# A change to a kernel

A Trainium2 kernel in Tile for eight cores. Each change is traced through the code before it is run; then its result is given, and at the end why.

## The inputs

From the reference program:

~~~python
kernel_name = 'mk_adj_ffn_d2_adj_r2_a0d0bd'
~~~

The reference program's inputs, by name, type and shape, before any split over the cores:

~~~text
x: bfloat16 [5000, 128]
adj: bfloat16 [5000, 5000]
L0_gnn_h0: bfloat16 [5000, 128]
L0_gnn_y: bfloat16 [5000, 16]
L0_ffn_Wr: bfloat16 [128, 8]
L0_ffn_W1s: bfloat16 [128, 512]
L0_ffn_b1s: bfloat16 [512]
L0_ffn_W2s: bfloat16 [512, 128]
L0_ffn_b2s: bfloat16 [128]
L0_ffn_W1p: bfloat16 [8, 128, 512]
L0_ffn_b1p: bfloat16 [8, 512]
L0_ffn_W2p: bfloat16 [8, 512, 128]
L0_ffn_b2p: bfloat16 [8, 128]
L1_gnn_weight: bfloat16 [257, 128]
L1_gnn_bias: bfloat16 [128]
L1_ffn_gate_w: bfloat16 [128, 8]
L1_ffn_gate_b: bfloat16 [8]
L1_ffn_W1: bfloat16 [8, 128, 256]
L1_ffn_b1: bfloat16 [8, 256]
L1_ffn_W2: bfloat16 [8, 256, 128]
L1_ffn_b2: bfloat16 [8, 128]
~~~

## The kernel

This version passes the check below.

~~~python
import concourse.bass as bass
from concourse import mybir
from concourse.masks import make_identity
ACT = mybir.ActivationFunctionType
ALU = mybir.AluOpType
AX = mybir.AxisListType
BF = mybir.dt.bfloat16
F32 = mybir.dt.float32
U32 = mybir.dt.uint32
HF = mybir.dt.float16
P = 125
T = 5
R = 8
NT = P * T
D = 128
FS = 512
H1 = 256
E = 8
WC = FS + FS // R + H1
GROUPS = ((0, 3), (3, 5))
ON_ACT = (1, 3)
def input_shard_spec():
    X = ("core_a", "core_b", "hbm")
    return {
        "x": (X, None),
        "L0_gnn_h0": (X, None),
        "L0_ffn_W1s": (None, X),
        "L0_ffn_b1s": (X,),
        "L0_ffn_W1p": (X, None, None),
        "L0_ffn_b1p": (X, None),
        "L1_ffn_W1": (X, None, None),
        "L1_ffn_b1": (X, None),
    }
def kernel(tc, ins, outs):
    nc = tc.nc
    out = outs[0]
    adj = ins["adj"]
    y = ins["L0_gnn_y"]
    C = y.shape[1]
    PS = bass.MemoryType.PSUM
    with tc.tile_pool(name="c", bufs=1) as cp, \
         tc.tile_pool(name="w", bufs=2) as wp, \
         tc.tile_pool(name="ps", bufs=2, space=PS) as pp:
        def sb(shape, dt, name, tag=None):
            return cp.tile(shape, dt, name=name, tag=tag or name)
        def psA(shape, dt, name):
            return pp.tile(shape, dt, name=name, tag="A")
        def psM(shape, dt, name):
            return pp.tile(shape, dt, name=name, tag="M", bufs=3)
        def psD(shape, dt, name):
            return pp.tile(shape, dt, name=name, tag="DG", bufs=1)
        NOSYNC = mybir.DependencyInfo(mybir.DependencyClass.NoSync, mybir.DependencyReason.DATA)
        SYNC = mybir.DependencyInfo(mybir.DependencyClass.Sync, mybir.DependencyReason.DATA)
        pe = [None]
        def mm(*a, **k):
            pe[0] = nc.tensor.matmul(*a, **k)
            return pe[0]
        def tr(*a, **k):
            pe[0] = nc.tensor.transpose(*a, **k)
            return pe[0]
        def after(inst, first, info=NOSYNC):
            tc.add_manual_dep(inst.ins, first.ins.name, info, reason="issue order")
        xj = sb([P, T, D], BF, "xj")
        nc.sync.dma_start(out=xj[:], in_=ins["x"].rearrange("(t p) d -> p t d", t=T))
        yl = sb([P, R * T, C], BF, "yl")
        yv = y.rearrange("(k p) c -> p k c", p=P)
        nc.sync.dma_start(out=yl[:, :16], in_=yv[:, :16])
        pid = nc.sync.partition_id()
        row0 = nc.sync.snap(pid * NT)
        ylo = sb([P, T, C], BF, "ylo")
        for ta, tb in GROUPS:
            nc.sync.dma_start(out=ylo[:, ta:tb], in_=y[bass.ds(row0 + ta * P, (tb - ta) * P), :]
                              .rearrange("(p t) c -> p t c", t=tb - ta))
        def load_rows(gi, r):
            ta, tb = GROUPS[gi]
            rc = wp.tile([P, 3, NT], BF, name="rc", tag="rc", bufs=8)
            d = nc.sync.dma_start(out=rc[:, :tb - ta], in_=adj[bass.ds(row0 + ta * P, (tb - ta) * P), r * NT:(r + 1) * NT]
                                  .rearrange("(p t) j -> p t j", t=tb - ta))
            return rc, d
        lead = [max(0, 256 - (tb - ta) * P) for ta, tb in GROUPS]
        def load_cols(gi, r):
            ta, tb = GROUPS[gi]
            n = (tb - ta) * P + lead[gi]
            bc = wp.tile([P, 3, NT], BF, name="bc", tag="rc", bufs=8)
            bc = bc.rearrange("p a b -> p (a b)")[:, :T * n].rearrange("p (t i) -> p t i", t=T)
            lo = ta * P - lead[gi]
            d = nc.sync.dma_start(out=bc, in_=adj[r * NT:(r + 1) * NT, bass.ds(row0 + lo, n)]
                                  .rearrange("(t p) i -> p t i", t=T))
            return bc, d
        queue = [("r", g, r) for g in range(len(GROUPS)) for r in range(R)] + [("c", g, r) for g in range(len(GROUPS)) for r in range(R)]
        big = {}
        def pump(upto):
            while queue and len(big) < upto:
                q = queue.pop(0)
                big[q] = load_rows(*q[1:]) if q[0] == "r" else load_cols(*q[1:])
        pump(2)
        ident = sb([128, 128], BF, "ident")
        make_identity(nc, ident[:])
        ident16 = sb([128, 128], HF, "ident16")
        nc.vector.tensor_copy(ident16[:], ident[:])
        ident32 = sb([128, 128], F32, "ident32")
        nc.vector.tensor_copy(ident32[:], ident[:])
        rowsel = sb([128, 8], F32, "rowsel")
        nc.vector.tensor_reduce(rowsel[:], ident.rearrange("p (s c) -> p s c", c=16), AX.X, ALU.add)
        zero = sb([128, 512], BF, "zero")
        nc.gpsimd.memset(zero[:], 0.0)
        onec = sb([P, 128], BF, "onec")
        nc.vector.memset(onec[:], 1.0)
        cen = sb([128, 128], BF, "cen")
        nc.vector.tensor_scalar(cen[:], ident[:], -1.0 / D, None, ALU.add)
        onesr = sb([1, 128], BF, "onesr")
        nc.vector.memset(onesr[:], 1.0 / D)
        phalf = sb([P, T], F32, "phalf")
        nc.gpsimd.memset(phalf[:], -0.5)
        gel = sb([1, P], BF, "gel")
        nc.scalar.activation(gel[:], onec[:1, :P], ACT.Gelu)
        iota8 = sb([P, E], F32, "iota8")
        nc.gpsimd.iota(iota8[:], pattern=[[1, E]], base=0, channel_multiplier=0,
                       allow_small_or_imprecise_dtypes=True)
        def ln_stats(src, k, nm):
            st = wp.tile([P, T, 6], F32, name="st" + nm, tag="st")
            mv = wp.tile([P, T, 2], F32, name="mv" + nm, tag="mv")
            for t in range(k):
                nc.vector.bn_stats(st[:, t, :], src[:, t, :])
                nc.vector.bn_aggr(mv[:, t, :], st[:, t, :])
            rs = wp.tile([P, T, 1], F32, name="rs" + nm, tag="rs")
            ve = wp.tile([P, T], F32, name="ve" + nm, tag="ve")
            nc.vector.tensor_scalar(ve[:, :k], mv[:, :k, 1], 1e-5, None, ALU.add)
            nc.gpsimd.tensor_tensor(rs[:, :k, 0], ve[:, :k], phalf[:, :k], ALU.pow)
            return mv, rs
        XA = D + 1
        xa0 = sb([P, T, XA], HF, "xa0")
        nc.gpsimd.memset(xa0[:, :, D:XA], 1.0)
        mv, rs = ln_stats(xj, T, "0")
        for t in range(T):
            xa_last = nc.vector.tensor_scalar(xa0[:, t, :D], xj[:, t, :], mv[:, t, 0:1], rs[:, t, 0:1],
                                    ALU.subtract, ALU.mult)
        warm = psM([128, 512], F32, "warm")
        for i in range(14):
            mm(warm[:, :512], zero[:, :128], zero[:], start=True, stop=True)
        xall = sb([P, R, T * XA], HF, "xall", tag="xall")
        with tc.collective(replica_groups=[list(range(R))], shared_outs=[xall[:]], sems=1) as cc:
            (sx,) = cc.sems
            nx = cc.remote_dma_broadcast_einops(xall[:], xa0.rearrange("p t d -> p (t d)"), remote_sem=sx,
                                                repeat="R p f -> S p R f")
            cc.wait_inc(sx, nx, acquire=[xall[:]])
        ypo = sb([P, T, 8, C], BF, "ypo")
        nc.vector.tensor_copy(ypo[:], ylo[:].unsqueeze(2).to_broadcast([P, T, 8, C]))
        yps = psA([128, T, P + 3], BF, "yps")
        for q in range(T):
            tr(yps[:, q, :P], ypo[:, q].rearrange("p a c -> p (a c)"), ident[:P, :P])
        yTo = sb([128, NT], BF, "yTo")
        nc.vector.tensor_copy(yTo.rearrange("c (t p) -> c t p", t=T), yps[:, :, :P])
        yr = sb([128, 8, NT], BF, "yr")
        def make_yr(gi):
            a, b = GROUPS[gi][0] * P, GROUPS[gi][1] * P
            for s8 in range(8):
                nc.vector.tensor_scalar(yr[:, s8, a:b], yTo[:, a:b], rowsel[:, s8:s8 + 1], None, ALU.mult)
        make_yr(0)
        yT = sb([128, T, P], BF, "yT")
        def make_yT(a, b):
            yps = psA([128, T, P + 3], BF, "yps")
            for q in range(a, b):
                tr(yps[:, q, :P], yl.rearrange("p k c -> p (k c)")[:, q * 128:(q + 1) * 128],
                                    ident[:P, :P])
            nc.scalar.activation(yT[:, a:b], yps[:, a:b, :P], ACT.Copy)
        make_yT(0, 2)
        wown = sb([128, WC], HF, "wown")
        wr32 = sb([128, 2 * E], F32, "wr32")
        wall = sb([128, R, WC], HF, "wall")
        wsh = sb([128, 4, R, FS // R // 4], HF, "wsh")
        wshf = wsh.rearrange("d c r f -> d (c r f)")
        def prepare_w1():
            for lo, hi, parts in ((0, FS, ((0, FS, 4),)), (FS, WC, ((FS, FS + 64, 4), (FS + 64, WC, 2)))):
                wps = psM([128, 512], F32, "wps")
                mm(wps[:, :hi - lo], cen[:], wq[:, lo:hi], start=True, stop=False)
                mm(wps[:, :hi - lo], onesr[:], bq[:, lo:hi], start=False, stop=True)
                for a, b, c in parts:
                    nc.scalar.activation(wown[:, a:b].rearrange("d (c f) -> d c f", c=c),
                                         wps[:, a - lo:b - lo].rearrange("d (f c) -> d c f", c=c), ACT.Copy)
            with tc.collective(replica_groups=[list(range(R))], shared_outs=[wall[:]], sems=1) as cc:
                (sw,) = cc.sems
                nw = cc.remote_dma_broadcast_einops(wall[:], wown[:], remote_sem=sw, repeat="R p f -> S p R f")
                cc.wait_inc(sw, nw, acquire=[wall[:]])
            nc.gpsimd.tensor_copy(wsh[:], wall[:, :, FS:FS + 64].rearrange("d r (c f) -> d c r f", c=4))
        w2p = sb([128, E, 4, D], BF, "w2p")
        w2s = sb([128, 4, D], BF, "w2s")
        b2 = sb([128, D], BF, "b2")
        nc.gpsimd.memset(b2[:], 0.0)
        v2 = sb([128, E, 2, D], BF, "v2")
        b2b = sb([128, D], BF, "b2b")
        nc.gpsimd.memset(b2b[:], 0.0)
        b2h = sb([128, D], HF, "b2h")
        gw = sb([128, 2, D], BF, "gw")
        gwe = sb([P, D], BF, "gwe")
        gb = sb([P, D], BF, "gb")
        xo = sb([P, T, D], BF, "xo")
        h0 = sb([P, T, D], BF, "h0")
        x1 = sb([P, T, D], F32, "x1")
        def load_w2():
            for ta, tb in GROUPS:
                for dst, src in ((xo, "x"), (h0, "L0_gnn_h0")):
                    nc.sync.dma_start(out=dst[:, ta:tb], in_=ins[src][ta * P:tb * P, :]
                                      .rearrange("(p t) d -> p t d", t=tb - ta))
            nc.sync.dma_start(out=w2p[:], in_=ins["L0_ffn_W2p"].rearrange("e (f c) d -> f e c d", c=4))
            nc.sync.dma_start(out=w2s[:], in_=ins["L0_ffn_W2s"].rearrange("(f c) d -> f c d", c=4))
            nc.sync.dma_start(out=b2b[:E, :], in_=ins["L1_ffn_b2"][:, :])
            nc.sync.dma_start(out=b2[:E, :], in_=ins["L0_ffn_b2p"][:, :])
            nc.sync.dma_start(out=b2[E:E + 1, :], in_=ins["L0_ffn_b2s"].rearrange("(o f) -> o f", o=1))
        def late(a):
            for inst in (nc.vector.tensor_copy(wr32[:], wr[:]),
                         nc.vector.tensor_copy(b2h[:], b2b[:]),
                         nc.vector.scalar_tensor_tensor(x1[:], h0[:], 0.1, xo[:], ALU.mult, ALU.add)):
                after(inst, am_inst[0])
        am_inst = [None]
        def load_w3():
            nc.sync.dma_start(out=gw[:], in_=ins["L1_gnn_weight"][0:256, :].rearrange("(a d) o -> d a o", a=2))
            nc.sync.dma_start(out=gwe[:], in_=ins["L1_gnn_weight"][256:257, :].partition_broadcast(P))
            nc.sync.dma_start(out=gb[:], in_=ins["L1_gnn_bias"].rearrange("(o f) -> o f", o=1).partition_broadcast(P))
            nc.sync.dma_start(out=v2[:], in_=ins["L1_ffn_W2"].rearrange("e (f c) d -> f e c d", c=2))
        fillers = []
        def fill(ns):
            while ns > 0 and fillers:
                try:
                    ns -= next(fillers[0])
                except StopIteration:
                    fillers.pop(0)
        def run(gen):
            for gap in gen:
                fill(gap)
        def bank(gi, name):
            tl = pp.tile([P, 512], F32, name=name, tag="S%d" % gi, bufs=1)
            mm(tl[:], zero[:, :P], zero[:], start=True, stop=False, skip_group_check=True)
            return tl
        def load_w1(gate):
            after(nc.sync.dma_start(out=wq[:, :FS], in_=ins["L0_ffn_W1p"][0]), gate, SYNC)
            nc.sync.dma_start(out=wq[:, FS:FS + 64], in_=ins["L0_ffn_W1s"][:, :])
            nc.sync.dma_start(out=wq[:, FS + 64:], in_=ins["L1_ffn_W1"][0])
            nc.sync.dma_start(out=bq[:, :FS], in_=ins["L0_ffn_b1p"][:, :])
            nc.sync.dma_start(out=bq[:, FS:FS + 64], in_=ins["L0_ffn_b1s"].rearrange("(o f) -> o f", o=1))
            nc.sync.dma_start(out=bq[:, FS + 64:], in_=ins["L1_ffn_b1"][:, :])
            nc.sync.dma_start(out=wr[:, :E], in_=ins["L0_ffn_Wr"][:, :])
            nc.sync.dma_start(out=wr[:, E:], in_=ins["L1_ffn_gate_w"][:, :])
            nc.sync.dma_start(out=br[:], in_=ins["L1_ffn_gate_b"].rearrange("(o f) -> o f", o=1).partition_broadcast(P))
        pump(3)
        d = nc.sync.dma_start(out=yl[:, 16:], in_=yv[:, 16:])
        after(d, xa_last, SYNC)
        wq = sb([128, WC], BF, "wq")
        bq = sb([1, WC], BF, "bq")
        wr = sb([128, 2 * E], BF, "wr")
        br = sb([P, E], BF, "br")
        load_w1(xa_last)
        pump(6)
        for i in (3, 4, 5):
            after(big[("r", 0, i)][1], xa_last, SYNC)
        at = sb([P, R * T, NT], BF, "at")
        Sb = {}
        def phase1(gi, hooks):
            ta, tb = GROUPS[gi]
            k = tb - ta
            n = k * P
            kk = 512 // n
            S = Sb[gi] = bank(gi, "S%d" % gi)
            pend = []
            last = [None]
            def drain(keep):
                while len(pend) > keep:
                    js, am = pend.pop(0)
                    for a, j in enumerate(js):
                        for t in range(k):
                            last[0] = mm(S[:, t * XA:(t + 1) * XA], am[:, a * n + t * P:a * n + (t + 1) * P],
                                             xall[:, j // T, (j % T) * XA:(j % T + 1) * XA],
                                             start=False, stop=(j == R * T - 1), skip_group_check=True)
            for i, j0 in enumerate(range(0, R * T, kk)):
                js = list(range(j0, min(j0 + kk, R * T)))
                if j0 in hooks:
                    hooks[j0]()
                pump(gi * R + j0 // T + 6)
                aps = psA([P, kk * k, P + 3], BF, "aps")
                for a, j in enumerate(js):
                    rc = big[("r", gi, j // T)][0]
                    u = j % T
                    for t in range(k):
                        ti = tr(aps[:, a * k + t, :P], rc[:, t, u * P:(u + 1) * P], ident[:P, :P])
                        if last[0] is not None:
                            after(ti, last[0])
                mps = psM([P, 512], F32, "mps")
                for a, j in enumerate(js):
                    mm(mps[:, a * n:(a + 1) * n], yT[:, j // 8, :], yr[:, j % 8, ta * P:tb * P],
                                     start=True, stop=True, skip_group_check=True)
                m = len(js)
                dst = at[:, j0:j0 + m, ta * P:tb * P]
                nc.scalar.activation(dst.rearrange("j a (t p) -> j a t p", p=P),
                                     aps[:, :m * k, :P].rearrange("j (a t) p -> j a t p", t=k), ACT.Copy)
                am = wp.tile([P, 512], BF, name="am", tag="am", bufs=10)
                am_inst[0] = nc.vector.tensor_tensor(am[:, :m * n].rearrange("j (a i) -> j a i", i=n),
                                        mps[:, :m * n].rearrange("j (a i) -> j a i", i=n), dst, ALU.mult)
                pend.append((js, am))
                drain(2 if gi or i >= 12 else 7)
                yield m * k * 200
            drain(0)
            yield 100
        def normed_T(src, k, nm):
            mv, rs = ln_stats(src, k, nm)
            xs = wp.tile([P, 3, D], F32, name="xs" + nm, tag="xs")
            for t in range(k):
                nc.vector.tensor_scalar(xs[:, t, :], src[:, t, :], mv[:, t, 0:1], rs[:, t, 0:1],
                                        ALU.subtract, ALU.mult)
            yield 5000
            tp = psA([128, 512], F32, "tp" + nm)
            for t in range(k):
                tr(tp[:, t * P:(t + 1) * P], xs[:, t, :], ident32[:P, :P])
            n = k * P
            xT = wp.tile([128, 3 * P], HF, name="xT" + nm, tag="xT", bufs=2)
            nc.scalar.activation(xT[:, :n], tp[:, :n], ACT.Copy, bias=1.0)
            xT32 = wp.tile([128, 3 * P], F32, name="xT32" + nm, tag="xT32", bufs=2)
            nc.vector.tensor_copy(xT32[:, :n], tp[:, :n])
            yield 700
            return xT, xT32
        gbf = sb([P, T, 128], HF, "gbf")
        nc.gpsimd.memset(gbf[:], 0.0)
        nc.gpsimd.memset(gbf[:, :, E:E + 1], 1.0)
        def route(xT, k, layer, nm):
            lps = (psD if layer else psA)([P, T, E], F32, "lps" + nm)
            for t in range(k):
                mm(lps[:, t, :], xT[:, t * P:(t + 1) * P], wr32[:, layer * E:(layer + 1) * E],
                                 start=True, stop=True)
            lg = wp.tile([P, T, E], F32, name="lg" + nm, tag="lg")
            if layer == 0:
                nc.vector.tensor_copy(lg[:, :k, :], lps[:, :k, :])
            else:
                nc.vector.tensor_tensor(lg[:, :k, :], lps[:, :k, :], br[:].unsqueeze(1).to_broadcast([P, k, E]), ALU.add)
            mx = wp.tile([P, T, 8], F32, name="mx" + nm, tag="mx")
            ix = wp.tile([P, T, 8], U32, name="ix" + nm, tag="ix")
            w = wp.tile([P, T, 3], F32, name="w" + nm, tag="w")
            ex = wp.tile([P, T, E], F32, name="ex" + nm, tag="ex")
            for t in range(k):
                nc.vector.max(mx[:, t, :], lg[:, t, :])
            if layer == 0:
                nc.vector.tensor_tensor(w[:, :k, 2], mx[:, :k, 0], mx[:, :k, 1], ALU.subtract)
                nc.scalar.activation(w[:, :k, 2], w[:, :k, 2], ACT.Tanh, scale=0.5)
            else:
                nc.vector.tensor_tensor(ex[:, :k, :], lg[:, :k, :], mx[:, :k, 0:1].to_broadcast([P, k, E]), ALU.subtract)
                nc.scalar.activation(ex[:, :k, :], ex[:, :k, :], ACT.Tanh, scale=0.5)
            for t in range(k):
                nc.vector.max_index(ix[:, t, :], mx[:, t, :], lg[:, t, :])
            g = wp.tile([P, T, E], F32, name="g" + nm, tag="g")
            o2 = wp.tile([P, T, E], F32, name="o2" + nm, tag="o2")
            io = iota8[:].unsqueeze(1).to_broadcast([P, k, E])
            nc.vector.tensor_tensor(g[:, :k, :], io, ix[:, :k, 0:1].to_broadcast([P, k, E]), ALU.is_equal)
            nc.vector.tensor_tensor(o2[:, :k, :], io, ix[:, :k, 1:2].to_broadcast([P, k, E]), ALU.is_equal)
            if layer == 0:
                nc.vector.tensor_scalar(w[:, :k, 0], w[:, :k, 2], 0.5, 0.5, ALU.mult, ALU.add)
                nc.vector.tensor_scalar(w[:, :k, 1], w[:, :k, 2], -0.5, 0.5, ALU.mult, ALU.add)
                nc.vector.tensor_tensor(g[:, :k, :], g[:, :k, :], w[:, :k, 0:1].to_broadcast([P, k, E]), ALU.mult)
                nc.vector.tensor_tensor(o2[:, :k, :], o2[:, :k, :], w[:, :k, 1:2].to_broadcast([P, k, E]), ALU.mult)
                nc.vector.tensor_tensor(g[:, :k, :], g[:, :k, :], o2[:, :k, :], ALU.add)
            else:
                nc.vector.tensor_tensor(g[:, :k, :], g[:, :k, :], o2[:, :k, :], ALU.add)
                nc.vector.tensor_scalar(lg[:, :k, :], ex[:, :k, :], -1.0, 1.0, ALU.mult, ALU.add)
                nc.vector.reciprocal(lg[:, :k, :], lg[:, :k, :])
                nc.vector.scalar_tensor_tensor(ex[:, :k, :], ex[:, :k, :], 1.0, lg[:, :k, :], ALU.add, ALU.mult)
                nc.vector.tensor_reduce(w[:, :k, 0], ex[:, :k, :], AX.X, ALU.add)
                nc.vector.tensor_tensor(g[:, :k, :], g[:, :k, :], ex[:, :k, :], ALU.mult)
                nc.vector.reciprocal(w[:, :k, 1], w[:, :k, 0])
                nc.vector.tensor_tensor(g[:, :k, :], g[:, :k, :], w[:, :k, 1:2].to_broadcast([P, k, E]), ALU.mult)
            return g
        def gates_T(g, ta, tb, nm):
            k = tb - ta
            nc.vector.tensor_copy(gbf[:, ta:tb, :E], g[:, :k, :])
            gps = psA([128, T, P + 3], HF, "gps" + nm)
            for t in range(k):
                tr(gps[:, t, :P], gbf[:, ta + t, :], ident16[:P, :P])
            gT = wp.tile([128, T * P], HF, name="gT" + nm, tag="gT", bufs=2)
            nc.vector.tensor_copy(gT[:, :k * P].rearrange("p (t i) -> p t i", i=P), gps[:, :k, :P])
            return gT
        def first(lhs, xT, n, nm):
            per = 512 // n
            h = wp.tile([128, 4 * 375], HF, name="h" + nm, tag="h", bufs=4)
            for i in range(0, 4, per):
                hp = psM([128, 512], F32, "hp" + nm)
                for c in range(per):
                    mm(hp[:, c * n:(c + 1) * n], lhs[i + c], xT[:, :n],
                                     start=True, stop=True, skip_group_check=True)
                nc.scalar.activation(h[:, i * n:(i + per) * n], hp[:, :per * n], ACT.Gelu)
            return h
        def feed0(xT, xT32, ta, k, nm, src, acc, gap):
            n = k * P
            units = [(0, wall[:, 0, :FS], w2p[:, 0]), (-1, wshf, w2s)]
            units += [(e, wall[:, e, :FS], w2p[:, e]) for e in range(1, E)]
            units = [(e, [w[:, c * 128:(c + 1) * 128] for c in range(4)], w2) for e, w, w2 in units]
            hs = [first(units[0][1], xT, n, nm)]
            g = route(xT32, k, 0, nm)
            base = src
            for i, (e, _, w2) in enumerate(units):
                if i + 1 < len(units):
                    hs.append(first(units[i + 1][1], xT, n, nm))
                yield gap
                h = hs.pop(0)
                if i == 1:
                    gT = gates_T(g, ta, ta + k, nm)
                yps = psA([P, 4, D], F32, "yps" + nm)
                for t in range(k):
                    for c in range(4):
                        mm(yps[:, t, :], h[:, c * n + t * P:c * n + (t + 1) * P], w2[:, c, :],
                                         start=(c == 0), stop=(c == 3 and e >= 0))
                    if e < 0:
                        mm(yps[:, t, :], gT[:, t * P:(t + 1) * P], b2[:], start=False, stop=True)
                if e < 0:
                    nc.vector.tensor_tensor(acc, yps[:, :k, :], base, ALU.add)
                else:
                    for t in range(k):
                        nc.vector.scalar_tensor_tensor(acc[:, t, :], yps[:, t, :], g[:, t, e:e + 1],
                                                       base[:, t, :], ALU.mult, ALU.add)
                base = acc
        zall = sb([P, R, T * D], HF, "zall")
        g2 = [zall[:, :, a * D:b * D] for a, b in GROUPS]
        x2 = sb([P, T, D], F32, "x2")
        x2n = sb([P, T, D], HF, "x2n")
        rl = sb([P, T, 2], F32, "rl")
        xqs = {}
        def stage2(gi, cc, gap):
            ta, tb = GROUPS[gi]
            k = tb - ta
            n = k * P
            nm = "a%d" % gi
            sv = Sb[gi][:, :k * XA].rearrange("p (t d) -> p t d", d=XA)
            nc.vector.tensor_scalar(rl[:, ta:tb, 0:1], sv[:, :, D:XA], 1e-12, None, ALU.max)
            nc.vector.reciprocal(rl[:, ta:tb, 1], rl[:, ta:tb, 0])
            nc.vector.tensor_scalar(rl[:, ta:tb, 1], rl[:, ta:tb, 1], 0.9, None, ALU.mult)
            for t in range(k):
                nc.vector.scalar_tensor_tensor(x1[:, ta + t, :], sv[:, t, :D], rl[:, ta + t, 1:2], x1[:, ta + t, :],
                                               ALU.mult, ALU.add)
            xT, xT32 = yield from normed_T(x1[:, ta:tb], k, nm)
            acc = x2[:, ta:tb]
            yield from feed0(xT, xT32, ta, k, nm, x1[:, ta:tb], acc, gap)
            mv, rs = ln_stats(acc, k, "b%d" % gi)
            for t in range(k):
                nc.vector.tensor_scalar(x2n[:, ta + t, :], acc[:, t, :], mv[:, t, 0:1], rs[:, t, 0:1],
                                        ALU.subtract, ALU.mult)
            yield 4000
            tp = psA([128, 4, 128], HF, "tq%d" % gi)
            for t in range(k):
                tr(tp[:, t, :P], x2n[:, ta + t, :], ident16[:P, :P])
            xj2 = sb([128, n], HF, "xj%d" % gi)
            nc.vector.tensor_copy(xj2.rearrange("d (p t) -> d t p", t=k), tp[:, :k, :P])
            xq = sb([128, k, P], HF, "xq%d" % gi)
            nc.scalar.activation(xq[:], tp[:, :k, :P], ACT.Copy)
            yield 700
            zp = psA([P, 4, D], F32, "zp%d" % gi)
            for t in range(k):
                mm(zp[:, t, :], xj2[:, t * P:(t + 1) * P], gw[:, 1, :], start=True, stop=True)
            z = sb([P, k, D], HF, "z%d" % gi)
            nc.scalar.activation(z[:], zp[:, :k, :], ACT.Copy)
            ni = cc.remote_dma_broadcast_einops(g2[gi], z.rearrange("p t d -> p (t d)"),
                                                remote_sem=cc.sems[gi], repeat="R p f -> S p R f")
            cc.wait_inc(cc.sems[gi], ni, acquire=[g2[gi]])
            xqs[gi] = xq
        ne = sb([P, T], F32, "ne")
        sel32 = sb([128, 32], F32, "sel32")
        nc.vector.tensor_reduce(sel32[:], ident.rearrange("p (c b) -> p b c", b=32), AX.X, ALU.add)
        def diagonal(gi):
            ta, tb = GROUPS[gi]
            k = tb - ta
            DG = pp.tile([128, 3, 32], F32, name="DG%d" % gi, tag="DG", bufs=1)
            step = 2 * T
            for j0 in range(0, R * T, step):
                pump((2 + gi) * R + j0 // T + 7)
                prev = pe[0]
                with tc.high_priority():
                    for j in range(j0, j0 + step):
                        bc = big[("c", gi, j // T)][0]
                        bv = bc[:, j % T, lead[gi]:].rearrange("j (p t) -> j t p", t=k)
                        for t in range(k):
                            for c in range(4):
                                a, b = 32 * c, min(32 * c + 32, P)
                                ci = mm(DG[a:b, t, :b - a], at[:, j, (ta + t) * P + a:(ta + t) * P + b], bv[:, t, a:b],
                                        start=(j == 0 and t == 0), stop=(j == R * T - 1), tile_position=(0, a),
                                        skip_group_check=True)
                                after(ci, prev)
                                prev = ci
                yield step * k * 25 + 220
            dgm = wp.tile([P, 3, 32], F32, name="dgm", bufs=1)
            nc.vector.memset(dgm[96:], 0.0)
            for a, b in ((0, 96), (96, P)):
                w = min(32, b - a)
                nc.vector.tensor_tensor(dgm[a:b, :k, :w], DG[a:b, :k, :w],
                                        sel32[a:b, :w].unsqueeze(1).to_broadcast([b - a, k, w]), ALU.mult)
            nc.vector.tensor_reduce(ne[:, ta:tb], dgm[:, :k, :], AX.X, ALU.add)
        Ob = {}
        pe_last = [None]
        def open_O(gi):
            ta, tb = GROUPS[gi]
            O = Ob[gi] = bank(gi, "O%d" % gi)
            for t in range(tb - ta):
                mm(O[:, t * D:(t + 1) * D], xqs[gi][:, t, :], gw[:, 0, :], start=False, stop=False,
                                 skip_group_check=True)
        def neighbours(gz, gi):
            za, zb = GROUPS[gz]
            ta, tb = GROUPS[gi]
            O = Ob[gi]
            for r in range(R):
                for v in range(za, zb):
                    for t in range(tb - ta):
                        pe_last[0] = mm(O[:, t * D:(t + 1) * D], at[:, r * T + v, (ta + t) * P:(ta + t + 1) * P],
                                         g2[gz][:, r, (v - za) * D:(v - za + 1) * D],
                                         start=False, stop=(gz == len(GROUPS) - 1 and r == R - 1 and v == zb - 1),
                                         skip_group_check=True)
                    yield (tb - ta) * 66
        def residual2(gi):
            ta, tb = GROUPS[gi]
            k = tb - ta
            nc.vector.tensor_tensor(x2[:, ta:tb], x2[:, ta:tb], gb[:].unsqueeze(1).to_broadcast([P, k, D]), ALU.add)
            for t in range(ta, tb):
                nc.vector.scalar_tensor_tensor(x2[:, t, :], gwe[:], ne[:, t:t + 1], x2[:, t, :], ALU.mult, ALU.add)
                mm(Ob[gi][:, (t - ta) * D:(t - ta + 1) * D], ident32[:P, :P], x2[:, t, :],
                                 start=False, stop=False, skip_group_check=True)
        oall = sb([P, R, T * D], BF, "oall", tag="xall")
        og = [oall[:, :, a * D:b * D] for a, b in GROUPS]
        x4 = sb([P, T, D], BF, "x4")
        def keep_warm(m):
            wt = psM([128, 512], F32, "wt")
            for _ in range(m):
                after(mm(wt[:], zero[:, :128], zero[:], start=True, stop=True), pe_last[0])
        def transposed(xs, k, xT, xT32, nm):
            n = k * P
            tp = psA([128, 512], F32, "tp" + nm)
            for t in range(k):
                pe_last[0] = tr(tp[:, t * P:(t + 1) * P], xs[:, t, :], ident32[:P, :P])
            nc.vector.tensor_copy(xT32, tp[:, :n])
            nc.scalar.activation(xT, tp[:, :n], ACT.Copy, bias=1.0)
        def stage4(cc):
            Os = [Ob[gi][:, :(b - a) * D].rearrange("p (t d) -> p t d", d=D) for gi, (a, b) in enumerate(GROUPS)]
            xT = sb([128, NT], HF, "xTd", tag="xj")
            xT32 = sb([128, NT], F32, "xT32d", tag="x1")
            acc = sb([P, T, D], F32, "acc", tag="x2")
            st = [ln_stats(Os[gi], b - a, "d%d" % gi) for gi, (a, b) in enumerate(GROUPS)]
            for gi, (ta, tb) in enumerate(GROUPS):
                keep_warm(5 if gi == 0 else 2)
                xs = wp.tile([P, 3, D], F32, name="xsd%d" % gi, tag="xs")
                mv, rs = st[gi]
                for t in range(tb - ta):
                    nc.vector.tensor_scalar(xs[:, t, :], Os[gi][:, t, :], mv[:, t, 0:1], rs[:, t, 0:1],
                                            ALU.subtract, ALU.mult)
                transposed(xs, tb - ta, xT[:, ta * P:tb * P], xT32[:, ta * P:tb * P], "d%d" % gi)
            g = route(xT32, T, 1, "d")
            blocks = [(0, 0), (1, 0), (2, 0), (3, 0), (0, 1), (1, 1), (2, 1), (3, 1)]
            hs = []
            def ahead(m):
                while len(hs) < min(m, len(blocks)):
                    u, gi = blocks[len(hs)]
                    ta, tb = GROUPS[gi]
                    lhs = [wall[:, 2 * u + c // 2, FS + 64 + (c % 2) * 128:FS + 64 + (c % 2) * 128 + 128] for c in range(4)]
                    hs.append(first(lhs, xT[:, ta * P:tb * P], (tb - ta) * P, "d%d%d" % (u, gi)))
            held = []
            def add_held(keep):
                while len(held) > keep:
                    gj, yv = held.pop(0)
                    for t in range(GROUPS[gj][1] - GROUPS[gj][0]):
                        mm(Os[gj][:, t, :], ident16[:P, :P], yv[:, t, :], start=False, stop=True,
                                         skip_group_check=True)
            ahead(2)
            seen = set()
            for i, (u, gi) in enumerate(blocks):
                ta, tb = GROUPS[gi]
                k = tb - ta
                n = k * P
                nm = "d%d%d" % (u, gi)
                ahead(i + 4)
                h = hs[i]
                for b in range(2):
                    e = 2 * u + b
                    on_act = e in ON_ACT
                    yps = (psD if on_act else psA)([P, 4, D], F32, "yps" + nm)
                    for t in range(k):
                        for c in range(2):
                            o = (b * 2 + c) * n + t * P
                            mm(yps[:, t, :], h[:, o:o + P], v2[:, e, c, :], start=(c == 0), stop=(c == 1))
                    if on_act:
                        yv = wp.tile([P, 3, D], HF, name="yv" + nm, tag="yv", bufs=2)
                        for t in range(k):
                            nc.scalar.activation(yv[:, t, :], yps[:, t, :], ACT.Copy, scale=g[:, ta + t, e:e + 1])
                        held.append((gi, yv))
                    else:
                        for t in range(k):
                            if gi not in seen:
                                nc.vector.tensor_scalar(acc[:, ta + t, :], yps[:, t, :], g[:, ta + t, e:e + 1], None, ALU.mult)
                            else:
                                nc.vector.scalar_tensor_tensor(acc[:, ta + t, :], yps[:, t, :], g[:, ta + t, e:e + 1],
                                                               acc[:, ta + t, :], ALU.mult, ALU.add)
                        seen.add(gi)
                    add_held(1)
                if i == 1:
                    gT = gates_T(g, 0, T, "d")
                    for gj, (a, b) in enumerate(GROUPS):
                        for t in range(a, b):
                            mm(Os[gj][:, t - a, :], gT[:, t * P:(t + 1) * P], b2h[:], start=False, stop=False,
                                             skip_group_check=True)
                if u == 3:
                    add_held(0)
                    nc.vector.tensor_tensor(x4[:, ta:tb], Os[gi], acc[:, ta:tb], ALU.add)
                    ni = cc.remote_dma_broadcast_einops(og[gi], x4[:, ta:tb].rearrange("p t d -> p (t d)"),
                                                        remote_sem=cc.sems[gi], repeat="R p f -> S p R f")
                    cc.wait_inc(cc.sems[gi], ni, acquire=[og[gi]])
                    nc.sync.dma_start(out=out.rearrange("(r n) d -> r n d", r=R)[:, ta * P:tb * P, :]
                                      .rearrange("r (p t) d -> p r (t d)", t=k), in_=og[gi])
        run(phase1(0, {13: lambda: make_yT(2, 5), 17: prepare_w1, 25: load_w2, 34: lambda: make_yr(1), 39: lambda: late(0)}))
        with tc.collective(replica_groups=[list(range(R))], shared_outs=[zall[:]], sems=len(GROUPS)) as cc:
            fillers.append(phase1(1, {20: load_w3}))
            run(stage2(0, cc, 600))
            fill(1e9)
            pump(22)
            fillers.append(diagonal(0))
            def mid():
                open_O(0)
                yield 100
                yield from neighbours(0, 0)
                yield from diagonal(1)
            fillers.append(mid())
            run(stage2(1, cc, 600))
        open_O(1)
        run(neighbours(0, 1))
        residual2(0)
        fill(1e9)
        residual2(1)
        run(neighbours(1, 0))
        fillers.append(neighbours(1, 1))
        with tc.collective(replica_groups=[list(range(R))], shared_outs=[oall[:]], sems=len(GROUPS)) as cc:
            fill(1e9)
            stage4(cc)
~~~

## The check

Each version is built for the chip and then run in the instruction-level simulator with its race detector on. The run must end, and the outputs must be finite and agree with the reference within bounds. A version can fail by a data race, a semaphore race, a deadlock, NaN or inf, wrong values, a read of memory that it has not written, or a refusal by the build. The simulator fills memory that was never written with NaN and refuses most reads of bytes that still belong to an earlier tile. Tile gives a tile its slot at its first write; tiles of one tag take their slots in the order in which the code first writes them, while other ready work may be reordered; a deadlock over slots is found when the kernel is built. The race detector takes semaphore waits and drains, with what follows from them, as order. Queue order serves between TensorE's matmuls and transposes, except in the row-tile case below; on another engine it does not order a compute instruction's write after an earlier compute instruction's read, whatever the distance. It also counts as data races, when nothing orders them, two engines on one PSUM bank and 32-partition quadrant, reads included; two matmuls from different row tiles of one tiling mode into one bank and quadrant; and two Pool instructions in which different Q7 cores both read or both write the same 16 partitions, the cores being counted from each operand's start partition. A wait on an engine's compute instruction covers its earlier compute instructions. Most reads of SBUF or PSUM bytes last written under another tensor's name are refused, padding included.

## Change 1, to the kernel above

~~~diff
--- before.py
+++ after.py
@@ -73,7 +73,7 @@
                               .rearrange("(p t) c -> p t c", t=tb - ta))
         def load_rows(gi, r):
             ta, tb = GROUPS[gi]
-            rc = wp.tile([P, 3, NT], BF, name="rc", tag="rc", bufs=8)
+            rc = wp.tile([P, tb - ta, NT], BF, name="rc", tag="rc%d" % gi, bufs=5)
             d = nc.sync.dma_start(out=rc[:, :tb - ta], in_=adj[bass.ds(row0 + ta * P, (tb - ta) * P), r * NT:(r + 1) * NT]
                                   .rearrange("(p t) j -> p t j", t=tb - ta))
             return rc, d
@@ -81,13 +81,16 @@
         def load_cols(gi, r):
             ta, tb = GROUPS[gi]
             n = (tb - ta) * P + lead[gi]
-            bc = wp.tile([P, 3, NT], BF, name="bc", tag="rc", bufs=8)
-            bc = bc.rearrange("p a b -> p (a b)")[:, :T * n].rearrange("p (t i) -> p t i", t=T)
+            bc = wp.tile([P, T, n], BF, name="bc", tag="rc%d" % gi, bufs=5)
             lo = ta * P - lead[gi]
-            d = nc.sync.dma_start(out=bc, in_=adj[r * NT:(r + 1) * NT, bass.ds(row0 + lo, n)]
+            d = nc.sync.dma_start(out=bc[:], in_=adj[r * NT:(r + 1) * NT, bass.ds(row0 + lo, n)]
                                   .rearrange("(t p) i -> p t i", t=T))
             return bc, d
-        queue = [("r", g, r) for g in range(len(GROUPS)) for r in range(R)] + [("c", g, r) for g in range(len(GROUPS)) for r in range(R)]
+        queue = [("r", 0, r) for r in range(R)]
+        queue += [q for r in range(R) for q in (("r", 1, r), ("c", 0, r))] + [("c", 1, r) for r in range(R)]
+        def need(q):
+            while q not in big:
+                pump(len(big) + 1)
         big = {}
         def pump(upto):
             while queue and len(big) < upto:
@@ -250,8 +253,8 @@
         wr = sb([128, 2 * E], BF, "wr")
         br = sb([P, E], BF, "br")
         load_w1(xa_last)
-        pump(6)
-        for i in (3, 4, 5):
+        pump(5)
+        for i in (3, 4):
             after(big[("r", 0, i)][1], xa_last, SYNC)
         at = sb([P, R * T, NT], BF, "at")
         Sb = {}
@@ -275,7 +278,10 @@
                 js = list(range(j0, min(j0 + kk, R * T)))
                 if j0 in hooks:
                     hooks[j0]()
-                pump(gi * R + j0 // T + 6)
+                r = min(R - 1, j0 // T + 4)
+                need(("r", gi, r))
+                if j0 // T > R - 4 and gi == 0:
+                    need(("r", 1, j0 // T - R + 4))
                 aps = psA([P, kk * k, P + 3], BF, "aps")
                 for a, j in enumerate(js):
                     rc = big[("r", gi, j // T)][0]
@@ -292,7 +298,7 @@
                 dst = at[:, j0:j0 + m, ta * P:tb * P]
                 nc.scalar.activation(dst.rearrange("j a (t p) -> j a t p", p=P),
                                      aps[:, :m * k, :P].rearrange("j (a t) p -> j a t p", t=k), ACT.Copy)
-                am = wp.tile([P, 512], BF, name="am", tag="am", bufs=10)
+                am = wp.tile([P, 512], BF, name="am", tag="am", bufs=9)
                 am_inst[0] = nc.vector.tensor_tensor(am[:, :m * n].rearrange("j (a i) -> j a i", i=n),
                                         mps[:, :m * n].rearrange("j (a i) -> j a i", i=n), dst, ALU.mult)
                 pend.append((js, am))
@@ -465,7 +471,7 @@
             DG = pp.tile([128, 3, 32], F32, name="DG%d" % gi, tag="DG", bufs=1)
             step = 2 * T
             for j0 in range(0, R * T, step):
-                pump((2 + gi) * R + j0 // T + 7)
+                need(("c", gi, min(R - 1, j0 // T + 4)))
                 prev = pe[0]
                 with tc.high_priority():
                     for j in range(j0, j0 + step):
@@ -609,7 +615,6 @@
             fillers.append(phase1(1, {20: load_w3}))
             run(stage2(0, cc, 600))
             fill(1e9)
-            pump(22)
             fillers.append(diagonal(0))
             def mid():
                 open_O(0)
@@ -617,7 +622,7 @@
                 yield from neighbours(0, 0)
                 yield from diagonal(1)
             fillers.append(mid())
-            run(stage2(1, cc, 600))
+            run(stage2(1, cc, 0))
         open_O(1)
         run(neighbours(0, 1))
         residual2(0)
~~~

### Trace

1. The hunks in order.
 - `load_rows`: the tile becomes `[P, tb - ta, NT]`, tag `rc0` or `rc1`, five slots each.
 - `load_cols`: the tile becomes `[P, T, n]` under the same two tags. The flat view goes, and the DMA writes `bc[:]`.
 - `queue`: r00..r07, then r10, c00, r11, c01, ... r17, c07, then c10..c17. `need(q)` pumps until q is present.
 - `pump(6)` becomes `pump(5)`, and the gate covers loads 3 and 4.
 - `phase1`: `need` replaces `pump`, with early group-1 loads during group 0.
 - `am`: 10 slots become 9.
 - `diagonal`: `need` replaces `pump`.
 - `pump(22)` is dropped, and `stage2(1, cc, 600)` becomes `stage2(1, cc, 0)`.

2. Shapes. rc0 rows take 3·625·2 = 3750 B. rc0 columns have n = 375 and take 5·375·2 = 3750 B. rc1 rows take 2500 B. rc1 columns have n = 250+6 = 256 and take 2560 B. The DMA source has n columns from row0+369, ending at row0+625, so it stays in range. The transposes read `rc[:, t, u * P:(u + 1) * P]` with t < k, and the diagonal reads `bc[:, j % T, lead[gi]:]`, which is 375 or 250 wide and splits by k. All of it is written by that tile's own DMA on all 125 partitions, so no byte of another name is read.

3. Space. Buffers go from 8·3776 = 30208 B to 5·3776 + 5·2560 = 31680 B (32-byte rounding), and `am` gives back 1024, so the growth is 448 B. Pool `c` rounds to about 141792 B, the largest parts being `at` 50016, `wall` 13312, `xall` 10336, `zall` 10240, `yr` 10016 and `w2p` 8192. Pool `w` formerly held 67136 B: rc 30208, `h` 12032, `am` 10240, `xs` 3072, `xT32` 3008, `gT` 2560, `xT` 1536, `yv` 1536, and about 2944 of small tiles. The new sum is 141792 + 67584 = 209376 B. The Trainium skill's SBUF page gives about 208 KiB usable, which leaves about 3.5 KB. It fits.

4. Slots of rc0 in phase 1, group 0 (kk = 1). Before the loop r00..r04 fill five slots. At j0 = 5, `need(("r",0,5))` takes r00's slot; its readers are j = 0..4, already written. At j0 = 10, r06 takes r01's; at 15, r07 takes r02's. At j0 = 25, `need(("r", 1, 1))` pumps r10, c00, r11. c00 takes r03's slot, whose readers are j = 15..19. At 30: c01 (r04's slot, read at 20..24) and r12. At 35: c02 (r05's slot, read at 25..29) and r13. No load here precedes its slot's readers.

5. Phase 1, group 1 (kk = 2). At j0 = 0, need r14 pumps c03 (r06's slot) and r14, the fifth rc1 tile. At j0 = 4 the pair is j = 4, 5, and r11 is present. At j0 = 6, need r15 pumps c04 (r07's slot) and r15 (r10's slot, whose last reader is j = 4 in the j0 = 4 trip). At j0 = 10, need r16 pumps c05 and r16. c05 is the fourteenth rc0 tile, so it needs c00's slot, and c00 is read only in `diagonal(0)`, written after phase 1 has ended.

6. Does that close a cycle? c05 waits for `diagonal(0)` at j = 0..4. Those matmuls follow `prev = pe[0]` and so come after earlier TensorE work, which includes the phase-1 transposes of r16 and r17. A cycle would need r16 to wait for c05. They share the sync engine but not a tag: r16 is `rc1` and takes r11's slot, read at j = 5..9. Order of first writes binds only tiles of one tag, and other ready work may be reordered, so r16, r17 and `load_w3` can be placed on the queue ahead of c05. Behind c05 in its own tag stand only c06 and c07, read at j = 30..39 of `diagonal(0)`, after the c00 reads. No cycle follows from the stated rules. The remaining risk is that the builder holds the whole engine on a blocked load, which no printed line shows.

7. rc1 onward. `diagonal(0)` at j0 = 20 needs c07: it takes c02's slot, read in the j0 = 10 trip. `diagonal(1)` at j0 = 0 pumps c10..c14 into the slots of r13..r17, all read by then. At j0 = 10, c15 and c16 take the slots of c10 and c11, read in the first trip; at 20, c17 takes c12's. Every key exists, so `need` ends.

8. `am` with nine slots. In group 0 `drain(7)` leaves at most seven pending, and the new tile makes eight. A tenth tile reuses the first, whose matmuls were already written. Closed by `drain(2 if gi or i >= 12 else 7)`.

9. Does gap 0 leave `Ob[0]` or `ne` unwritten before use? In `stage2(1)` the gaps are 5000, 700, nine zeros, 4000, 700. `diagonal(0)` yields 4·970 = 3880, leaving 1120; the next call runs its tail and writes `ne[:, 0:3]`. `mid` then runs `open_O(0)` (100) and six steps of 198. The 700 gives four more. The 4000 takes the remaining fourteen (2772) and two steps of 720 from `diagonal(1)`; the last 700 takes a third. During `run(neighbours(0, 1))` the first gap of 132 takes the fourth step and the second runs the tail, writing `ne[:, 3:5]`. `residual2(0)` then finds both `Ob[0]` and `ne`, and `residual2(1)` follows `fill(1e9)`.

10. Does moving `diagonal(1)` beside `open_O(1)` touch a shared bank? DG is its own tag, and O0 and O1 have S0 and S1. `open_O(1)` takes S1 after `stage2(1)` has read `Sb[1]`. DG1 takes the DG bank after DG0's mask reads, written in the tail of `diagonal(0)`. The first `psD` user is in `stage4`. The matmuls are all TensorE, with the tile positions unchanged. Column tiles may share a bank by the Trainium skill's PSUM page, and all have row position 0.

11. DMA gating: r05 loses its explicit wait on `xa_last`, but that was for pacing. Its slot wait on the r00 transposes orders the only bytes it overwrites. Operands of each DMA keep their dtype and dims, so nothing new is illegal.

12. Weighing. No certain fault was found. The riskiest new access is the load of c05 into c00's slot ahead of c00's readers. The separate tag in `tag="rc%d" % gi` closes it, since it lets r16 and r17 proceed. A deadlock at build is the leading alternative, with space a distant second. The forecast is that the version passes.

Verdict before the run: it passes the check (chance of passing: 73 in 100).

### Result

The version deadlocked.

~~~text
concourse.bass_interp.DeadlockException: Deadlock detected!
Tile dgm_2654 (needed by I-2655, InstMemset from kernel.py::490) is waiting for a slot of tag 'dgm' (without tag= or offset=, a tile's tag is its name) of pool 'w' (bufs=1); all of that tag's slots are held by dgm_1983.
Tile O1_2566 (needed by I-2567, InstMatmult from kernel.py::56) is waiting for a slot of tag 'S1' of pool 'ps' (bufs=1); all of that tag's slots are held by S1_825.
Tile bc_902 (needed by I-903, InstDMACopy from kernel.py::86) is waiting for a slot of tag 'rc0' of pool 'w' (bufs=5); all of that tag's slots are held by bc_592, bc_656, bc_728, bc_827, bc_868.
Tile mps_1433 (needed by I-1434, InstMatmult from kernel.py::56) is waiting for a slot of tag 'M' of pool 'ps' (bufs=3); all of that tag's slots are held by mps_1341, mps_1372, mps_1418.
If the tiles on a line above must be live at the same time, raise bufs= for their tag or give some of them another tag.
Core 0, ins I-905, InstDMACopy from kernel.py::77 deadlocked waiting for instruction I-903, InstDMACopy from kernel.py::86 to start in instruction I-905
Core 0, ins I-1013, InstDMACopy from kernel.py::86 deadlocked waiting for instruction I-903, InstDMACopy from kernel.py::86 to start in instruction I-1013
Core 0, ins I-1013, InstDMACopy from kernel.py::86 deadlocked waiting for instruction I-905, InstDMACopy from kernel.py::77 to start in instruction I-1013
Core 0, ins I-1015, InstDMACopy from kernel.py::77 deadlocked waiting for instruction I-1013, InstDMACopy from kernel.py::86 to start in instruction I-1015
Core 0, ins I-1015, InstDMACopy from kernel.py::77 deadlocked waiting for instruction I-905, InstDMACopy from kernel.py::77 to start in instruction I-1015
Core 0, ins I-1337, InstMatmult from kernel.py::59 deadlocked waiting for instruction I-905, InstDMACopy from kernel.py::77 to complete in instruction I-1337
[cut]
~~~

## Trying a fix

The message leaves bc_902 waiting for a slot of `rc0` held by bc_592, bc_656, bc_728, bc_827 and bc_868, and I-905, a row load, waiting for I-903, bc_902's load, to start. By the new `queue`, bc_902 is c05 and I-905 is r16. At j0 = 10 of group 1, `need` pumps both. c05 needs c00's slot, which only `diagonal(0)` reads; that read comes after group 1's transposes, and I-1337 waits for I-905. Step 6 rejected this cycle, but the `adj` loads that the message names start in written order. I-1013 and I-1015, likely c06 and r17, repeat it. The list is cut. The interleaving line set it off. A repair must write r15, r16 and r17 before the sixth column load. Reordering `queue` keeps five slots and the early columns; more slots would cost scarce space.

~~~diff
--- before.py
+++ after.py
@@ -88,5 +88,6 @@
             return bc, d
         queue = [("r", 0, r) for r in range(R)]
-        queue += [q for r in range(R) for q in (("r", 1, r), ("c", 0, r))] + [("c", 1, r) for r in range(R)]
+        queue += [q for r in range(5) for q in (("r", 1, r), ("c", 0, r))] + [("r", 1, r) for r in range(5, R)]
+        queue += [("c", 0, r) for r in range(5, R)] + [("c", 1, r) for r in range(R)]
         def need(q):
             while q not in big:
~~~

Only c00 to c04 now precede r17, in the slots of r03 to r07, whose readers are written earlier. `diagonal(0)` pumps c05 and c06 at j0 = 10 and c07 at 20, after the reads of c00, c01 and c02. `diagonal(1)` reuses r13 to r17, then its own read tiles. Every slot wait points backward, even on an ordered queue. Space is unchanged; the total in step 3 and a fault hidden behind the deadlock are the remaining risks. Chance of passing: 86 in 100.

The patched version passed the check.

The pass confirms that the new order of `queue` removes the deadlock and that space holds; the patched version was not run on a chip. It cures the fault and keeps five slots per tag. The loads of c05 and c06 are now written in `diagonal(0)` instead of `phase1`, where they had no free slot; c07 was written in `diagonal(0)` already. "A repair must write r15, r16 and r17" is too strong: r15 already preceded c05, and with seven `rc0` slots c05 and c06 would take the slots of r06 and r07, though two more slots take 7552 B and step 3 leaves about 3.5 KB.

## Why change 1 failed

The message shows what decides: each row load that it names on the sync queue waits for the column load written before it to start, even though their tiles have different tags. A column load that waits for a slot therefore holds the row loads behind it. Before the change, the queue put every row load ahead of every column load, so no column load could stand in front of a row load that `phase1` needs.

On a chip. The build stops while the instructions are being ordered, so no program exists and nothing reaches a chip.

The trace in hindsight. Step 6 went wrong. It found c05 waiting on `diagonal(0)` with r16 behind it, then dismissed the pair with "They share the sync engine but not a tag" and "other ready work may be reordered". That permits a reordering and promises none for this DMA. The step named the remaining risk, that the builder holds the engine on a blocked load; step 12 still called the separate tag the line that closes it.

The printed code showed the danger: both loads are `nc.sync.dma_start`, c05 is written first, and c00's readers are written after all of `phase1(1)`.

The slot counts in steps 4, 5 and 7 recount correctly. The patched version passed with the rest of the change in place, so no second fault was hidden behind the deadlock.

To carry over. To the lesson belongs its condition: when a change interleaves two streams of loads on one DMA queue, and each load waits for the one written before it to start, as the message shows here, check each load that must wait for a slot: no load queued behind it may feed the work that frees that slot, even if the two use different tags.
